# A change to a kernel

A Trainium2 kernel in raw Bass. Each change is traced through the code before it is run; then its result is given, and at the end why.

## The inputs

From the reference program:

~~~python
kernel_name = 'mk_seq_preln_d2_jaxref_r4_1a75cc'
~~~

The reference program's inputs, by name, type and shape:

~~~text
L0_attn_x: float32 [2, 1024, 1024]
L0_attn_wq: float32 [1024, 1024]
L0_attn_wk: float32 [1024, 256]
L0_attn_wv: float32 [1024, 256]
L0_attn_wo: float32 [1024, 1024]
L0_ffn_W_res: float32 [16, 1024]
L0_ffn_W_pre: float32 [4, 1024]
L0_ffn_W_post: float32 [4, 1024]
L0_ffn_H_res_base: float32 [4, 4]
L0_ffn_H_pre_base: float32 [4]
L0_ffn_H_post_base: float32 [4]
L0_ffn_gate: float32 [1]
L0_ffn_W_branch: float32 [256, 256]
L1_attn_Wq: float32 [1024, 1024]
L1_attn_Wk: float32 [1024, 256]
L1_attn_Wv: float32 [1024, 256]
L1_attn_Wo: float32 [1024, 1024]
L1_ffn_W_base: float32 [1024, 1024]
L1_ffn_b_base: float32 [1024]
L1_ffn_W_gate: float32 [8, 1024]
L1_ffn_W_thr: float32 [1024]
L1_ffn_b_thr: float32 [1]
L1_ffn_A_w: float32 [8, 16, 1024]
L1_ffn_B_w: float32 [8, 1024, 16]
~~~

## The kernel

This version passes the check below. Parts that the changes do not touch are left out, as marked.

~~~python
from contextlib import ExitStack, contextmanager
import numpy as np
import concourse.bass as bass
from concourse import mybir
F32 = mybir.dt.float32
F32R = mybir.dt.float32r
BF16 = mybir.dt.bfloat16
ALU = mybir.AluOpType
ACT = mybir.ActivationFunctionType
AX = mybir.AxisListType
P = 128
B, S, D = 2, 1024, 1024
# ... lines 13 to 16 left out
HD = 32
NG = 8
GH = 4
BANK = 512
# ... lines 21 to 29 left out
UNITS = [(qc, ki) for qc in range(NQC) for ki in range(4 * qc + 4)]
NU = len(UNITS)
DIAGONAL = [e for e, (qc, ki) in enumerate(UNITS) if ki >= 4 * qc]
CHUNK_END = [e for e, (qc, ki) in enumerate(UNITS) if ki == 4 * qc + 3]
def unit_offset(e):
    qc, ki = UNITS[e]
    return max(0, ki * P - qc * BANK)
def score_uses():
    out = []
    for qt in range(ST_):
        for kc in range(qt // 4 + 1):
            n = min(BANK, (qt + 1) * P - kc * BANK)
            m = BANK // n if BANK % n == 0 else 1
            for h in range(0, GH, m):
                out.append((qt, kc, n, tuple(range(h, h + m)), kc == qt // 4))
    return out
USES = score_uses()
SECOND_HALF = [qt for qt, *_ in USES].index(ST_ // 2)
# ... lines 48 to 55 left out
    after = {step: [] for unit in steps for step in unit}
# ... lines 57 to 82 left out
        for i in range(ST_):
            after[steps[i][0]] += [("XS", i)]
            after[steps[i][2]] += [("XN", i)]
            after[steps[i + 2][1]] += [("XT", i)]
            after[steps[i + 2][2]] += [("XC", i)] + [("XL", i + NX_AHEAD)] * (i + NX_AHEAD < ST_)
        first = [("XL", i) for i in range(NX_AHEAD)]
        for i in range(PIECES):
            after[steps[10][i * 3 // PIECES]] += [("P", "next", i)]
    order = [("ST", 0, 0), ("ST", 0, 1)] + ([("HI", 1), ("LO", 1), ("RS", 1)] if full_s else []) + first
    for unit in steps:
        for step in unit:
            order += [step] + after[step]
    return order + [("NORM", 1)]
def prologue():
    order = []
    for p in range(6):
        for c in range(2):
            for i in range(PIECES):
                order += [("P", p, c, i)]
        if p in VALUES:
            order += [("VT", p, 0), ("VT", p, 1)]
    out, k, n = [], 0, 0
    for step in order:
        out.append(step)
        if step[0] == "P" and (4, 0) <= step[1:3] <= (5, 0):
            n += 1
            while k * S_STEPS < n * len(USES) and k < len(USES):
                out.append(("S", k))
                k += 1
            if n == S_STEPS:
                out.append(("MT", 0))
    assert k == len(USES)
    return out[PIECES:]
S_STEPS = 3 * PIECES - 5
VALUES = (3, 4)
LO_ORDER = (0, 1, 2, 5)
def bank_plan(order, spare=()):
    last, plan, n, held = {}, {}, 0, None
    for step in order:
        what = step[0]
        if what == "P" and step[-1] == 0:
            held = spare[len([k for k in plan if k[0] == "P"]) % len(spare)] if spare else \
                min((0, 1), key=lambda x: last.get(x, -1))
            plan[step[:-1]] = [None, held, last.get(held, -1)]
        if what == "P" and step[-1] == PIECES - 1:
            plan[step[:-1]][0] = n
            last[held], held = n, None
            n += 1
        if what in ("S", "MT", "VT"):
            bank = min((x for x in (0, 1) if x != held), key=lambda x: last.get(x, -1))
            plan[step] = [n, bank, last.get(bank, -1)]
            last[bank] = n
            n += 1
    return plan, n
def attention(nc, sem, layer, x_in, wqkv, cos_in, sin_in, swap, oT_d):
    kT_d = nc.dram_tensor(f"kT_{layer}", (2, B, NG * HD, S), F32, kind="Internal").ap()
    q_d = nc.dram_tensor(f"q_{layer}", (2, 2, P, S), F32, kind="Internal").ap()
    m_d = nc.dram_tensor(f"rowmax_{layer}", (2, GH * ST_, P), F32, kind="Internal").ap()
    scale = 1.0 / float(np.sqrt(np.float32(HD)))
    s = {n: sem(f"a{layer}_{n}") for n in (
        "const", "table", *(f"xf{i}" for i in range(NX_BUF)), *(f"xl{i}" for i in range(NX_AHEAD)), "stats", "pow", "z_ready", "zT_ready", "zT_hi", "zT_evac",
# ... lines 144 to 150 stand in the diff
    stacked, k_stacked = [[s[f"qs{i}{c}"] for c in range(2)] for i in range(2)], (s["ks0"], s["ks1"])
    QS, KS = 3 * 16, 3 * 16
    ZT0, W0, SH0, R0, E0, PV0, AC0, N0, ST0, DMA0 = 4, 2, 1, 4, 2, 2, 2, 1, 2, 16
    pro, body, body6, body7 = prologue(), iteration(), iteration(proj=False), iteration(False, False)
    ahead7 = iteration(False, False, True)
    plan_pro, U_PRO = bank_plan(pro, spare=(2, 3, 4, 5))
    plan = {id(order): bank_plan(order)[0] for order in (body, body6, body7, ahead7)}
    U_IT, U_IT6 = bank_plan(body)[1], bank_plan(body6)[1]
    U_BATCH = U_PRO + 6 * U_IT + U_IT6 + 1
    RB = 20
    with ExitStack() as ctx:
        def sb(name, shape, dt=F32):
            return ctx.enter_context(nc.sbuf_tensor(f"a{layer}_{name}", shape, dt))
        ident = sb("ident", [P, P])
        identb = sb("identb", [P, P], BF16)
        negmask = sb("negmask", [P, P], BF16)
        ones = sb("ones", [P, HD])
        nhalf = sb("nhalf", [P, 1])
        cos = sb("cos", [P, S])
        sin = sb("sin", [P, S])
        xin = [sb(f"xin{i}", [P, D]) for i in range(2)]
        stat = [sb(f"stat{i}", [P, 2, 6]) for i in range(2)]
        mv = [sb(f"mv{i}", [P, 4]) for i in range(2)]
        xT = [sb(f"xT_{n}", [P, KC, S], F32R) for n in ("hi", "lo")]
        wraw = [sb(f"wraw{i}", [P, KC, P]) for i in range(2)]
        w = [[sb(f"w_{n}{i}", [P, KC, P], F32R) for n in ("hi", "lo")] for i in range(2)]
        rot = [sb(f"rot{i}", [P, BANK]) for i in range(2)]
        swp = [sb(f"swp{i}", [P, BANK]) for i in range(2)]
        stg = [sb(f"stg_{n}", [P, S], F32R) for n in ("hi", "lo")]
        qst = [sb(f"qst{i}", [P, GH, S], F32R) for i in range(2)]
        kst = [sb(f"kst{i}", [P, S], F32R) for i in range(2)]
        vT = sb("vT", [P, S])
        vall = sb("vall", [P, ST_, NG * HD])
        vg = [sb(f"vg{i}", [P, ST_, HD]) for i in range(2)]
        prob = [sb(f"prob{i}", [P, GH, BANK]) for i in range(2)]
        mx = sb("mx", [P, 2, GH * ST_])
        mT = sb("mT", [GH * ST_, P])
        pvs = sb("pvs", [P, BANK])
        dens = sb("dens", [P, BANK])
        oT = [sb(f"oT{i}", [P, BANK]) for i in range(2)]
        pst = ctx.enter_context(nc.psum_tensor(f"a{layer}_pst", [P, 2, 2, BANK], F32))
        psh = ctx.enter_context(nc.psum_tensor(f"a{layer}_psh", [P, 2, BANK], F32))
        ppv = ctx.enter_context(nc.psum_tensor(f"a{layer}_ppv", [P, BANK], F32))
        pden = ctx.enter_context(nc.psum_tensor(f"a{layer}_pden", [P, BANK], F32))
        xbuf = [x[:, :] for x in xin] + [p[:, 2 * i:2 * i + 2, :].rearrange("p h n -> p (h n)")
                                         for p in prob for i in range(2)]
        x_next = [x[:, :] for x in xin] + [vT[:, :], wraw[0][:, :, :].rearrange("p k n -> p (k n)")]
        mx_hq = [mx[:, i, :].rearrange("p (h q) -> p h q", q=ST_) for i in range(2)]
        block = ctx.enter_context(nc.Block())
        def bank(i):
            return psh[:, i, :] if i < 2 else pst[:, (i - 2) // 2, i % 2, :]
        def pst_banks(k, half):
            return pst[:, k % 2, half, :]
        def psh_banks(k, half):
            return psh[:, half, :]
        def batches(eng, batch):
            with eng.Fori(0, B - 1) as b:
                batch(b, False)
            batch(B - 1, True)
        def over_groups(b, eng, group, last):
            u0 = 1 + b * U_BATCH + U_PRO
            with eng.Fori(0, NG // 2 - 1) as j:
                for par in range(2):
                    group(body, b, j * 2 + par, j, par, u0 + (j * 2 + par) * U_IT)
            group(body6, b, NG - 2, NG // 2 - 1, 0, u0 + 6 * U_IT)
            group(body7 if last else ahead7, b, NG - 1, NG // 2 - 1, 1, u0 + 6 * U_IT + U_IT6)
        @block.sync
        def _(sp):
            def load_w(n, chunk, par):
                sp.wait_ge(s["w_ready"], n + 1)
                sp.dma_start(wraw[par][:, :, :], wqkv[chunk]).then_inc(w_loaded[par], 16)
            def store_k(b, p):
                sp.wait_ge(s["q_lo"], b * RB + 2 * p + 2)
                for part in range(2):
                    sp.dma_start(kT_d[part, ds(b, 1), p * P:(p + 1) * P, :].rearrange("o p n -> p (o n)"),
                                 stg[part][:, :].bitcast(F32)).then_inc(s["k_out"], 16)
            def stack_queries(u, par, c):
                cols = slice(c * BANK, (c + 1) * BANK)
                for part in range(2):
                    sp.dma_start(q_d[par, part, :, cols], stg[part][:, cols].bitcast(F32)).then_inc(s["q_out"], 16)
                sp.wait_ge(s["q_out"], (u + 1) * 32)
                for row, part in enumerate((0, 1, 0)):
                    sp.dma_start(qst[par][row * HD:(row + 1) * HD, :, cols].bitcast(F32),
                                 q_d[par, part, :, cols].rearrange("(h p) n -> p h n", p=HD))\
                        .then_inc(stacked[par][c], 16)
            def stack_keys(b, g, par):
                for row, part in enumerate((0, 0, 1)):
                    src = kT_d[part, ds(b, 1), ds(g * HD, HD), :].rearrange("o p n -> p (o n)")
                    sp.dma_start(kst[par][row * HD:(row + 1) * HD, :].bitcast(F32), src).then_inc(k_stacked[par], 16)
            def row_max(b, g, par):
                n = b * NG + g
# ... lines 242 to 248 stand in the diff
                sp.dma_start(oT_d[ds(g, 1), :, ds(b * ST_ + qc * 4, 4), :].rearrange("o p t n -> p (o t) n"),
                             oT[qc][:, :].rearrange("p (t n) -> p t n", n=P)).then_inc(o_stored[qc], 16)
            def group(order, b, g, gh, par, u):
                n = b * NG + g
                for what, k, *_ in order:
                    if what == "WL":
                        load_w(b * N_WCHUNK + g + 8, g + 8, par)
                    if what == "RS" and k == 0:
                        sp.wait_ge(s["st_ready"], ST0 + (n * NU + CHUNK_END[0]) * 2 + 2)
                        sp.wait_ge(s["q_lo"], b * RB + 4 + (g + 2) * 2 + 1)
                        stack_queries(b * 2 * NG + (g + 2) * 2, par, 0)
                    if what == "RK":
                        sp.wait_ge(s["st_ready"], ST0 + n * 2 * NU + 2 * NU)
                        sp.sem_inc(s["sp_turn"], 1)
                        stack_keys(b, g + 2, par)
                    if what == "RS" and k == 1:
                        sp.wait_ge(s["q_lo"], b * RB + 4 + (g + 1) * 2 + 2)
                        stack_queries(b * 2 * NG + (g + 1) * 2 + 1, 1 - par, 1)
                    if what == "MT":
                        row_max(b, g + 1, 1 - par)
                    if what == "NORM":
                        store_o(b, g, k)
                    if what == "XL":
                        if k == 0:
                            sp.wait_ge(s["w_ready"], W0 + (b + 1) * N_WCHUNK + 1)
                            sp.sem_inc(s["sp_turn"], 1)
                        if k >= NX_AHEAD:
                            sp.wait_ge(s["zT_ready"], ZT0 + ((b + 1) * ST_ + k - NX_AHEAD) * 2 + 2)
                            sp.sem_inc(s["sp_turn"], 1)
                        sp.dma_start(x_next[k % NX_AHEAD], x_in[ds((b + 1) * S + k * P, P), :])\
                            .then_inc(x_loaded[k % NX_AHEAD], 16)
            for credited in (s["m_out"], *o_stored):
                sp.sem_inc(credited, DMA0)
            for k in range(ST_):
                if k == NX_BUF:
                    load_w(0, 0, 0)
                    sp.dma_start(cos[:, :], cos_in).then_inc(s["table"], 16)
                    sp.dma_start(sin[:, :], sin_in).then_inc(s["table"], 16)
                    load_w(1, 1, 1)
                if k >= NX_BUF:
                    sp.wait_ge(s["zT_ready"], ZT0 + (k - NX_BUF) * 2 + 2)
                sp.dma_start(xbuf[k % NX_BUF], x_in[k * P:(k + 1) * P, :]).then_inc(x_first[k % NX_BUF], 16)
            def batch(b, last):
                sp.wait_ge(s["zT_ready"], ZT0 + (b + 1) * 2 * ST_)
                sp.sem_inc(s["sp_turn"], 1)
                for p in range(2, 8):
                    load_w(b * N_WCHUNK + p, p, p % 2)
                    if p in (2, 3):
                        store_k(b, p - 2)
                    if p in (4, 7):
                        g = p // 7
                        sp.wait_ge(s["k_out"], b * 64 + 64)
                        sp.sem_inc(s["sp_turn"], 1)
                        sp.wait_ge(s["st_ready"], ST0 + b * NG * 2 * NU)
                        sp.sem_inc(s["sp_turn"], 1)
                        if g == 1:
                            row_max(b, 0, 0)
                        stack_keys(b, g, g)
                        for c in range(2 - g):
                            sp.wait_ge(s["q_lo"], b * RB + 4 + 2 * g + c + 1)
                            stack_queries(b * 2 * NG + g * 2 + c, g, c)
                over_groups(b, sp, group, last)
            batches(sp, batch)
            for qc in range(NQC):
                sp.wait_ge(o_stored[qc], DMA0 + 16 * B * NG)
            for par in range(2):
                sp.wait_ge(w_loaded[par], 16 * (B * N_WCHUNK // 2 + 1))
        @block.gpsimd
        def _(pool):
            def reciprocal_deviation(tile, k):
                pool.wait_ge(s["stats"], tile + 1)
                pool.tensor_tensor(mv[k % 2][:, 3:4], mv[k % 2][:, 2:3], nhalf[:, :], ALU.pow).then_inc(s["pow"], 1)
            def copy_v(b, g, par):
                pool.sem_inc(s["pool_turn"], 1)
                pool.tensor_copy(vg[par][:, :, :], vall[:, :, ds(g * HD, HD)]).then_inc(s["vg_ready"], 1)
            def group(order, b, g, gh, par, u):
                n = b * NG + g
                for what, e, *half in order:
                    if what == "ST" and half == [1] and e in DIAGONAL:
                        off = unit_offset(e)
                        pool.wait_ge(s["exp_done"], E0 + (n * NU + e) * 2 + 2)
                        pool.sem_inc(s["pool_turn"], 1)
                        blk = prob[e % 2][:, :, off:off + P]
                        pool.affine_select(out=blk, in_=blk, compare_op=ALU.is_ge, fill=0.0, base=0,
                                           pattern=[[0, GH], [1, P]], channel_multiplier=-1)\
                            .then_inc(s["mask_done"], 1)
                    if what == "XS":
                        reciprocal_deviation((b + 1) * ST_ + e, e)
                if order is body:
                    pool.wait_ge(s["pv_done"], PV0 + n * NU + NU)
                    copy_v(b, g + 2, par)
            pool.memset(ident[:, :], 0.0)
            pool.memset(negmask[:, :], 0.0)
# ... lines 342 to 350 stand in the diff
                               pattern=[[-1, P]], channel_multiplier=1)
            pool.drain()
            pool.tensor_copy(identb[:, :], ident[:, :])
# ... lines 354 to 359 stand in the diff
                copy_v(b, 1, 1)
                over_groups(b, pool, group, last)
            batches(pool, batch)
        @block.scalar
        def _(act):
            def w_hi(n, half_n, par):
                act.wait_ge(w_loaded[par], half_n * 16 + 16)
                act.wait_ge(s["roped"], 2 * n + 2)
                act.activation(w[par][0][:, :, :], wraw[par][:, :, :], ACT.Copy).then_inc(s["w_hi"], 1)
            def xT_hi(tile, k, banks):
                for half in range(2):
                    act.wait_ge(s["zT_ready"], ZT0 + tile * 2 + half + 1)
                    act.activation(xT[0][:, 4 * half:4 * half + 4, k * P:(k + 1) * P],
                                   banks(k, half).rearrange("p (k n) -> p k n", n=P), ACT.Copy).then_inc(s["zT_hi"], 1)
            def part_hi(n, c):
                act.wait_ge(s["roped"], R0 + 2 * n + c + 1)
                act.activation(stg[0][:, c * BANK:(c + 1) * BANK], rot[c][:, :], ACT.Copy).then_inc(s["q_hi"], 1)
            def group(order, b, g, gh, par, u):
                n = b * NG + g
                for what, k, *part in order:
                    if what == "ST":
                        off = unit_offset(k)
                        half = part[0]
                        if half == 0:
                            act.wait_ge(s["pv_done"], n * NU + k + 1)
                        act.wait_ge(s["st_ready"], ST0 + (n * NU + k) * 2 + half + 1)
                        act.activation(prob[k % 2][:, 2 * half:2 * half + 2, off:], pst[:, half, :, off:],
                                       ACT.Exp, scale=scale).then_inc(s["exp_done"], 1)
                    if what == "PV" and part == [1] and k in CHUNK_END:
                        q = n * 2 + CHUNK_END.index(k)
                        act.wait_ge(s["pv_done"], PV0 + n * NU + k + 1)
                        act.wait_ge(s["norm_done"], q + 1)
                        act.copy(pvs[:, :], ppv[:, :]).then_inc(s["acc_copied"], 1)
                        act.copy(dens[:, :], pden[:, :]).then_inc(s["acc_copied"], 1)
                    if what == "WS":
                        w_hi(b * N_WCHUNK + g + 7, b * 6 + gh + 3 + par, 1 - par)
                    if what == "XC":
                        xT_hi((b + 1) * ST_ + k, k, psh_banks)
                    if what == "HI" and k == 0:
                        act.wait_ge(stacked[1 - par][0], (b * 4 + gh + par + 1) * QS)
                        part_hi(b * N_WCHUNK + g + 6, 0)
                    if what == "HI" and k == 1:
                        act.wait_ge(stacked[par][1], (b * 4 + gh + 1) * QS)
                        part_hi(b * N_WCHUNK + g + 5, 1)
            act.drain().then_inc(s["exp_done"], E0)
            act.drain().then_inc(s["acc_copied"], AC0)
            for k in range(ST_):
                xT_hi(k, k, pst_banks)
                if k == 1:
                    w_hi(0, 0, 0)
            def batch(b, last):
                for p in range(6):
                    w_hi(b * N_WCHUNK + p + 1, b * 6 + (p + 1) // 2, (p + 1) % 2)
                    if p == 1:
                        act.wait_ge(s["k_out"], b * 64 + 32)
                    if p == 2:
                        act.wait_ge(s["k_out"], b * 64 + 64)
                    if p == 5:
                        act.wait_ge(stacked[0][0], (b * 4 + 1) * QS)
                    if p not in VALUES:
# ... lines 420 to 424 left out
        def _(dve):
# ... lines 426 to 438 left out
                dve.wait_ge(s["pow"], tile + 1)
                dve.tensor_scalar(buf, buf, mv[k % 2][:, 0:1], mv[k % 2][:, 3:4], ALU.subtract, ALU.mult)\
                    .then_inc(s["z_ready"], 1)
            def xT_lo(tile, k, banks):
                for half in range(2):
                    dve.wait_ge(s["zT_hi"], tile * 2 + half + 1)
                    at = (slice(None), slice(4 * half, 4 * half + 4), slice(k * P, (k + 1) * P))
                    dve.tensor_tensor(xT[1][at], banks(k, half).rearrange("p (k n) -> p k n", n=P),
                                      xT[0][at].bitcast(F32), ALU.subtract).then_inc(s["zT_evac"], 1)
            def rotate(u, at, c):
                dve.drain()
                dve.wait_ge(s["sh_ready"], u + 1)
                dve.tensor_tensor(rot[c][:, :], bank(at), cos[:, c * BANK:(c + 1) * BANK], ALU.mult)
                dve.stream_shuffle(swp[c][:, :], bank(at), swap).then_inc(s["sh_free"], 1)
# ... lines 453 to 461 left out
            def maximum(u, at, k):
                qt, kc, n, heads, _ = USES[k]
                m = len(heads)
                dve.wait_ge(s["sh_ready"], u + 1)
                dve.tensor_reduce(mx_hq[kc][:, heads[0]:heads[0] + m, qt],
                                  psh[:, at, 0:m * n].rearrange("p (m n) -> p m n", n=n), AX.X, ALU.max)\
                    .then_inc(s["sh_free"], 1)
            def max_rows(u, at):
# ... lines 470 to 472 left out
                dve.tensor_copy(mT[:, :], psh[0:GH * ST_, at, 0:P]).then_inc(s["sh_free"], 1)
                dve.drain().then_inc(s["mT_ready"], 1)
            def group(order, b, g, gh, par, u):
                n = b * NG + g
                for step in order:
                    what, k = step[:2]
                    if what == "P" and step[-1] == PIECES - 1:
                        i, at, _ = plan[id(order)][step[:-1]]
                        rotate(u + i, at, 0 if k == "next" else k)
                    if what == "S":
                        i, at, _ = plan[id(order)][step]
                        maximum(u + i, at, k)
                    if what == "MT":
                        i, at, _ = plan[id(order)][step]
                        dve.drain()
                        dve.wait_ge(s["m_out"], DMA0 + (n + 1) * 16)
                        max_rows(u + i, at)
# ... lines 490 to 526 left out
            def batch(b, last):
                w_lo(b * N_WCHUNK + 1, 1)
                for step in pro:
                    what, p = step[:2]
                    if what == "P":
                        c, piece = step[2:]
                        if piece < PIECES - 1:
                            continue
                        i, at, _ = plan_pro[step[:-1]]
                        u = 1 + b * U_BATCH + i
                        if c == 0:
                            w_lo(b * N_WCHUNK + p + 1, (p + 1) % 2)
                        if p in VALUES:
                            dve.wait_ge(s["sh_ready"], u + 1)
                            dve.tensor_copy(vT[:, c * BANK:(c + 1) * BANK], bank(at)).then_inc(s["sh_free"], 1)
                            dve.drain().then_inc(s["roped"], 1)
                        else:
                            rotate(u, at, c)
                        if c == 1 and p not in VALUES:
                            for h in range(2 if p < 5 else 1):
                                part_lo(b * RB + 2 * LO_ORDER.index(p) + h, h)
                    if what == "VT":
                        i, at, _ = plan_pro[step]
                        c = step[2]
                        dve.wait_ge(s["sh_ready"], 1 + b * U_BATCH + i + 1)
                        dve.tensor_copy(vall[:, 4 * c:4 * c + 4, (p - VALUES[0]) * P:(p - VALUES[0] + 1) * P],
                                        bank(at).rearrange("p (k n) -> p k n", n=P)).then_inc(s["sh_free"], 1)
                        dve.drain().then_inc(s["v_ready"], 1)
                    if what == "S":
                        i, at, _ = plan_pro[step]
                        maximum(1 + b * U_BATCH + i, at, p)
                    if what == "MT":
                        i, at, _ = plan_pro[step]
                        dve.drain()
                        dve.wait_ge(s["m_out"], DMA0 + b * NG * 16)
                        max_rows(1 + b * U_BATCH + i, at)
                over_groups(b, dve, group, last)
            batches(dve, batch)
        @block.tensor
        def _(pe):
            def project(n, u, where, par, c, piece):
                _, at, prev = where
                if piece == 0:
                    pe.wait_ge(s["w_ready"], W0 + n + 1)
                    pe.wait_ge(s["sh_free"], SH0 + u + prev + 1)
                passes = [(k, a, x) for k in range(KC) for a, x in ((0, 0), (0, 1), (1, 0))]
                step = len(passes) // PIECES
                for i in range(piece * step, (piece + 1) * step):
                    k, a, x = passes[i]
                    mm = pe.matmul(bank(at), w[par][a][:, k, :], xT[x][:, k, c * BANK:(c + 1) * BANK],
                                   start=(i == 0), stop=(i == len(passes) - 1))
                if piece == PIECES - 1:
                    mm.then_inc(s["sh_ready"], 1)
            def x_transposes(tile, k, buf, banks, n_banks):
                pe.wait_ge(s["z_ready"], tile + 1)
                for half in range(2):
                    pe.wait_ge(s["zT_evac"], ZT0 + tile * 2 + half + 1 - n_banks)
                    for i in range(4):
                        tr = pe.transpose(banks(k, half)[:, i * P:(i + 1) * P],
                                          buf[:, (4 * half + i) * P:(4 * half + i + 1) * P], ident[:, :])
                    tr.then_inc(s["zT_ready"], 1)
            def row_scores(u, where, par, k):
                _, at, prev = where
# ... lines 590 to 597 stand in the diff
                                       start=False, stop=True, skip_group_check=True)
                mm.then_inc(s["sh_ready"], 1)
            def transpose_max(n, u, where):
                _, at, prev = where
                pe.wait_ge(s["mx_ready"], n + 1)
                pe.wait_ge(s["sh_free"], SH0 + u + prev + 1)
                pe.transpose(psh[0:GH * ST_, at, 0:P], mx[:, 0, :], ident[:, :]).then_inc(s["sh_ready"], 1)
            def group(order, b, g, gh, par, u):
                n = b * NG + g
                for step in order:
                    what, k = step[:2]
                    if what == "XT":
                        if k == 0:
                            pe.wait_ge(s["sh_free"], SH0 + u)
                            pe.sem_inc(s["pe_turn"], 1)
                        x_transposes((b + 1) * ST_ + k, k, x_next[k % NX_AHEAD], psh_banks, 2)
                    if what == "P" and k == "next":
                        if step[-1] == 0:
                            pe.wait_ge(s["zT_evac"], ZT0 + (b + 2) * 2 * ST_)
                            pe.sem_inc(s["pe_turn"], 1)
                        project((b + 1) * N_WCHUNK, u, plan[id(order)][step[:-1]], 0, 0, step[-1])
                    elif what == "P":
                        project(b * N_WCHUNK + g + 6, u, plan[id(order)][step[:-1]], par, k, step[-1])
                    if what == "S":
                        if k == 0:
                            pe.wait_ge(k_stacked[1 - par], (b * 4 + gh + par + 1) * KS)
                        if k in (0, SECOND_HALF):
                            pe.wait_ge(stacked[1 - par][int(k > 0)], (b * 4 + gh + par + 1) * QS)
                        row_scores(u, plan[id(order)][step], 1 - par, k)
                    if what == "MT":
                        transpose_max(n + 1, u, plan[id(order)][step])
                    if what == "ST":
                        qc, ki = UNITS[k]
                        half = step[2]
                        off = min(unit_offset(k), BANK // 2)
                        if k == 0 and half == 0:
# ... lines 634 to 641 stand in the diff
                        qc, ki = UNITS[k]
                        off = unit_offset(k)
                        part = step[2]
                        if part == 0:
                            if k == 0:
                                pe.wait_ge(s["vg_ready"], n + 1)
                            if k in DIAGONAL:
                                pe.wait_ge(s["mask_done"], n * len(DIAGONAL) + DIAGONAL.index(k) + 1)
                            else:
                                pe.wait_ge(s["exp_done"], E0 + (n * NU + k) * 2 + 2)
                            if ki == 0:
                                pe.wait_ge(s["acc_copied"], (n * 2 + qc) * 2 + 2)
                        acc, lhs = ((ppv, vg[par][:, ki, :]), (pden, ones[:, :]))[part]
                        for h in range(GH):
                            mm = pe.matmul(acc[h * HD:(h + 1) * HD, off:], lhs, prob[k % 2][:, h, off:],
                                           start=(ki == 0), stop=(ki == 4 * qc + 3), skip_group_check=True)
                        if part == 1:
                            mm.then_inc(s["pv_done"], 1)
            pe.wait_ge(s["const"], 1)
            pe.sem_inc(s["zT_ready"], ZT0)
            pe.sem_inc(s["pv_done"], PV0)
            pe.sem_inc(s["st_ready"], ST0)
            for k in range(ST_):
                x_transposes(k, k, xbuf[k % NX_BUF], pst_banks, 4)
                if k >= ST_ // 2:
                    if k == ST_ // 2:
                        pe.wait_ge(s["zT_evac"], ZT0 + ST_)
                    for i in range(2 * PIECES // ST_):
                        project(0, 0, (0, 0, -1), 0, 0, (k - ST_ // 2) * 2 * PIECES // ST_ + i)
            def batch(b, last):
# ... lines 672 to 677 stand in the diff
                    u = 1 + b * U_BATCH
                    if what == "P":
                        project(b * N_WCHUNK + p, u, plan_pro[step[:-1]], p % 2, step[2], step[3])
                    if what == "VT":
                        _, at, prev = plan_pro[step]
                        c = step[2]
                        if c == 0:
                            pe.wait_ge(s["roped"], R0 + (b * N_WCHUNK + p) * 2 + 2)
                        pe.wait_ge(s["sh_free"], SH0 + u + prev + 1)
                        for k in range(4):
                            tr = pe.transpose(psh[:, at, k * P:(k + 1) * P],
                                              vT[:, (4 * c + k) * P:(4 * c + k + 1) * P], ident[:, :])
                        tr.then_inc(s["sh_ready"], 1)
                    if what == "S":
                        if p == 0:
                            pe.wait_ge(k_stacked[0], (b * 4 + 1) * KS)
                        if p in (0, SECOND_HALF):
                            pe.wait_ge(stacked[0][int(p > 0)], (b * 4 + 1) * QS)
                        row_scores(u, plan_pro[step], 0, p)
                    if what == "MT":
                        transpose_max(b * NG, u, plan_pro[step])
                pe.wait_ge(s["sh_free"], SH0 + 1 + b * U_BATCH + U_PRO)
                pe.sem_inc(s["pe_turn"], 1)
                over_groups(b, pe, group, last)
            batches(pe, batch)
def output_projection(nc, sem, layer, oT_d, wo, x_in, x_out):
    s = {n: sem(f"o{layer}_{n}") for n in (
        *(f"wl{k}" for k in range(KC)), "w_hi", "w_lo", "ol0", "ol1", "o_hi", "o_lo", "x0", "x1", "mm", "sum", "st0", "st1")}
    w_loaded, o_loaded, x_loaded, stored = ([s[f"wl{k}"] for k in range(KC)], (s["ol0"], s["ol1"]), (s["x0"], s["x1"]),
                                            (s["st0"], s["st1"]))
    M0, L0, S0, DMA0 = 8, 2, 4, 16
    TURNS = NT // 4
    with ExitStack() as ctx:
        def sb(name, shape, dt=F32):
            return ctx.enter_context(nc.sbuf_tensor(f"o{layer}_{name}", shape, dt))
        wraw = [sb(f"wraw{k}", [P, D]) for k in range(KC)]
        w = [sb(f"w_{n}", [P, KC, D], F32R) for n in ("hi", "lo")]
        oraw = [sb(f"oraw{i}", [P, NG, 2 * P]) for i in range(2)]
        o = [[sb(f"o_{n}{i}", [P, NG, 2 * P], F32R) for n in ("hi", "lo")] for i in range(2)]
        xres = [sb(f"xres{i}", [P, D]) for i in range(2)]
        pout = ctx.enter_context(nc.psum_tensor(f"o{layer}_pout", [P, 2, 2, BANK], F32))
        block = ctx.enter_context(nc.Block())
        @block.sync
        def _(sp):
            def load_w(k):
                sp.dma_start(wraw[k][:, :], wo[k * P:(k + 1) * P, :]).then_inc(w_loaded[k], 16)
            def load_o(i, par):
                sp.wait_ge(s["o_lo"], i + 1)
                sp.dma_start(oraw[par][:, :, :].rearrange("p g (t n) -> p g t n", n=P),
                             oT_d[:, :, ds(i * 2, 2), :].rearrange("g p t n -> p g t n")).then_inc(o_loaded[par], 16)
            for i in range(2):
                sp.sem_inc(stored[i], DMA0)
            load_w(0)
            load_o(0, 0)
            for k in range(1, KC):
                load_w(k)
            load_o(1, 1)
            def turn(j, more):
                for q in range(4):
                    sp.wait_ge(stored[q % 2], DMA0 + (j * 2 + q // 2) * 16)
                    sp.dma_start(xres[q % 2][:, :], x_in[ds((j * 4 + q) * P, P), :]).then_inc(x_loaded[q % 2], 16)
                    if q % 2 == 1:
                        sp.wait_ge(s["sum"], S0 + (j * 4 + q) * 2)
                        sp.dma_start(x_out[ds((j * 4 + q - 1) * P, P), :], xres[0][:, :]).then_inc(stored[0], 16)
                        if more:
                            load_o(j * 2 + 2 + q // 2, q // 2)
                        sp.wait_ge(s["sum"], S0 + (j * 4 + q) * 2 + 2)
                        sp.dma_start(x_out[ds((j * 4 + q) * P, P), :], xres[1][:, :]).then_inc(stored[1], 16)
            with sp.Fori(0, TURNS - 1) as j:
                turn(j, True)
            turn(TURNS - 1, False)
            for i in range(2):
                sp.wait_ge(stored[i], DMA0 + 16 * NT // 2)
        @block.scalar
        def _(act):
            def o_hi(i, i_half, par):
                act.wait_ge(o_loaded[par], i_half * 16 + 16)
                act.wait_ge(s["mm"], M0 - 4 + i * 4)
                act.activation(o[par][0][:, :, :], oraw[par][:, :, :], ACT.Copy).then_inc(s["o_hi"], 1)
# ... lines 757 to 766 left out
        def _(dve):
# ... lines 768 to 779 left out
            def turn(j, more):
                for q in range(4):
# ... lines 782 to 786 left out
                    for half in range(2):
                        cols = slice(half * BANK, (half + 1) * BANK)
                        dve.wait_ge(s["mm"], M0 + (j * 4 + q) * 2 + half + 1)
# ... lines 790 to 795 left out
        def _(pe):
            pe.sem_inc(s["mm"], M0)
            def turn(j, first=False):
                for q in range(4):
# ... lines 800 to 807 left out
                    for products in groups:
                        pe.wait_ge(s["sum"], (j * 4 + q) * 2 + products[-1][1] + 1)
                        for i, (k, half, a, x) in enumerate(products):
                            if len(groups) == 1 and i % 6 == 0:
                                pe.wait_ge(s["w_lo"], k + 1)
                            mm = pe.matmul(pout[:, q % 2, half, :], o[par][a][:, k, (q % 2) * P:(q % 2 + 1) * P],
# ... lines 814 to 816 left out
                            if k == KC - 1 and a == 1:
                                mm.then_inc(s["mm"], 1)
# ... lines 819 to 821 left out
NS = 4
C = D // NS
NL = NS * NS + 2 * NS
SINKHORN_ITERS = 50
TAU = 0.1
def mixing_layer(nc, sem, oT_d, wo, x_in, w24, base24, gate, w_branch, x_out):
    s = {n: sem(f"h_{n}") for n in (
        "const", "small", *(f"wl{k}" for k in range(KC)), "w_hi", "w_lo", "ol0", "ol1", "o_hi", "o_lo", "x0", "x1", "mm", "sum",
# ... lines 830 to 835 left out
    with ExitStack() as ctx:
        def sb(name, shape, dt=F32):
            return ctx.enter_context(nc.sbuf_tensor(f"h_{name}", shape, dt))
# ... lines 839 to 866 left out
        pout = ctx.enter_context(nc.psum_tensor("h_pout", [P, 2, BANK], F32))
        pz = ctx.enter_context(nc.psum_tensor("h_pz", [P, 2, BANK], F32))
        plg = ctx.enter_context(nc.psum_tensor("h_plg", [P, 2, BANK], F32))
        ppre = ctx.enter_context(nc.psum_tensor("h_ppre", [P, BANK], F32))
        py = ctx.enter_context(nc.psum_tensor("h_py", [P, BANK], F32))
# ... lines 872 to 887 left out
        def _(sp):
# ... lines 889 to 897 left out
            for i in range(2):
                sp.sem_inc(x_loaded[i], DMA0)
# ... lines 900 to 933 left out
        def _(act):
            def o_hi(t, j, par):
                act.wait_ge(o_loaded[par], j * 16 + 16)
                act.wait_ge(s["mm"], 2 * t + 2)
# ... lines 938 to 977 left out
            act.wait_ge(s["mm"], M0 + 2 * NT)
# ... lines 979 to 1005 left out
        def _(dve):
# ... lines 1007 to 1019 left out
            def turn(t, j, par, first, last):
# ... lines 1021 to 1023 left out
                for half in range(2):
                    cols = x[:, ds(t, 1), half * BANK:(half + 1) * BANK].rearrange("p o n -> p (o n)")
                    dve.wait_ge(s["mm"], M0 + 2 * t + half + 1)
# ... lines 1027 to 1127 left out
        def _(pe):
            def project(t, par):
                pe.wait_ge(s["o_lo"], L0 + t + 1)
                for half in range(2):
                    pe.wait_ge(s["sum"], 2 * t + half + 1)
                    passes = [(k, a, b) for k in range(KC) for a, b in ((0, 0), (0, 1), (1, 0))]
                    for i, (k, a, b) in enumerate(passes):
                        mm = pe.matmul(pout[:, half, :], o[:, par, a, k, :], w[:, b, k, half * BANK:(half + 1) * BANK],
                                       start=(i == 0), stop=(i == len(passes) - 1))
                    mm.then_inc(s["mm"], 1)
# ... lines 1138 to 1145 left out
            def logits(t, par):
                pe.wait_ge(s["read"], t + 1)
                pe.wait_ge(s["zT"], ZT0 + 2 * t + 2)
                for k in range(KC):
                    mm = pe.matmul(plg[:, par, 0:NL], zT[par][:, k, :], w24_sb[:, k, :],
                                   start=(k == 0), stop=(k == KC - 1))
                mm.then_inc(s["logit"], 1)
            pe.wait_ge(s["const"], 1)
            pe.sem_inc(s["mm"], M0)
            pe.sem_inc(s["zT_ready"], ZR0)
            pe.sem_inc(s["logit"], LG0)
            pe.sem_inc(s["pre_ready"], PR0)
            pe.sem_inc(s["y_ready"], YR0)
            pe.sem_inc(s["mix"], MI0)
            pe.wait_ge(s["o_lo"], L0 + 1)
            for k in range(KC):
                pe.wait_ge(s["w_lo"], k + 1)
                for half in range(2):
                    for i, (a, b) in enumerate(((0, 0), (0, 1), (1, 0))):
                        mm = pe.matmul(pout[:, half, :], o[:, 0, a, k, :], w[:, b, k, half * BANK:(half + 1) * BANK],
                                       start=(k == 0 and i == 0), stop=(k == KC - 1 and i == 2),
                                       skip_group_check=True)
                    if k == KC - 1:
                        mm.then_inc(s["mm"], 1)
# ... lines 1170 to 1181 left out
            with pe.Fori(0, NT) as t:
# ... lines 1183 to 1185 left out
                for c in range(C // P):
                    for n in range(NS):
                        mm = pe.matmul(ppre[:, c * P:(c + 1) * P], z[0][:, n * C + c * P:n * C + (c + 1) * P],
                                       dg[0][:, n, :], start=(n == 0), stop=(n == NS - 1))
                mm.then_inc(s["pre_ready"], 1)
                pe.wait_ge(s["y"], t + 1)
                pe.wait_ge(s["preT"], PT0 + t + 1)
                for k in range(C // P):
                    mm = pe.matmul(py[:, 0:C], preT[:, k, :], wb[:, k, :], start=(k == 0), stop=(k == C // P - 1))
                mm.then_inc(s["y_ready"], 1)
            pe.wait_ge(s["y"], Y0 + NT)
            with pe.Fori(0, NT // 2) as j:
                for par in range(2):
                    t = j * 2 + par
                    pe.wait_ge(s["mixed"], t + 1)
                    for i in range(HALF):
                        for n in range(NS + 1):
# ... lines 1203 to 1206 left out
                            mm = pe.matmul(pout[:, par, i * C:(i + 1) * C], dg[par][:, i * (NS + 1) + n, :], rhs,
                                           start=(n == 0), stop=(n == NS), skip_group_check=True)
                    mm.then_inc(s["mix"], 1)
NE, NR = 8, 16
ER = NE * NR
NX = 256
# ... lines 1213 to 1215 left out
def expert_ffn(nc, sem, x_in, w_base, w_small, w_b, bias, b_thr, x_out):
# ... lines 1217 to 1224 left out
    with ExitStack() as ctx:
        def sb(name, shape, dt=F32):
            return ctx.enter_context(nc.sbuf_tensor(f"e_{name}", shape, dt))
# ... lines 1228 to 1247 left out
        pex = ctx.enter_context(nc.psum_tensor("e_pex", [P, 2, BANK], F32))
        pout = ctx.enter_context(nc.psum_tensor("e_pout", [P, 2, 2, BANK], F32))
# ... lines 1250 to 1261 left out
        def _(sp):
# ... lines 1263 to 1268 left out
            for q in range(4):
                sp.sem_inc(stored[q], DMA0)
# ... lines 1271 to 1297 left out
                pool.tensor_tensor(mv[par][:, 3:4], mv[par][:, 2:3], nhalf[:, :], ALU.pow).then_inc(s["pow"], 1)
# ... lines 1299 to 1427 left out
        def _(pe):
# ... lines 1429 to 1437 left out
            def products(t, par, last=False, first=False):
# ... lines 1439 to 1443 left out
                for k in range(KC):
                    for a, b in THREE:
                        mm = pe.matmul(pex[:, par, 0:NX], zT[par][a][:, k, :], wsmall[b][:, k, :],
                                       start=(n == 0), stop=(n == 3 * KC - 1))
                        n += 1
                mm.then_inc(s["ex"], 1)
# ... lines 1450 to 1467 left out
                for half in range(2):
                    for n, (a, b) in enumerate(THREE):
                        mm = pe.matmul(pout[:, par, half, :], hwT[a][:, :], wexp[b][:, half * BANK:(half + 1) * BANK],
                                       start=False, stop=(n == 2))
                    mm.then_inc(s["out"], 1)
            pe.wait_ge(s["const"], 1)
            pe.sem_inc(s["zT_ready"], ZR0)
# ... lines 1475 to 1554 left out
~~~

## The check

Each version is built for the chip and then run in the instruction-level simulator with its race detector on. The run must end, and the outputs must be finite and agree with the reference within bounds. A version can fail by a data race, a semaphore race, a deadlock, NaN or inf, wrong values, a read of memory that it has not written, or a refusal by the build. The simulator fills memory that was never written with NaN and refuses most reads of bytes that still belong to an earlier tile.

## Change 1, to the kernel above

~~~diff
--- before.py
+++ after.py
@@ -144,7 +144,7 @@
         "wl0", "wl1", "w_hi", "w_ready", "sh_ready", "sh_free", "roped", "q_hi", "q_lo", "v_ready",
         "k_out", "q_out", "qs00", "qs01", "qs10", "qs11", "ks0", "ks1", "mx_ready", "mT_ready", "m_out", "mr0", "mr1", "st_ready",
         "exp_done", "mask_done", "pv_done", "acc_copied", "norm_done", "vg_ready", "os0", "os1",
-        "pool_turn", "sp_turn", "pe_turn")}
+        "padded", "pool_turn", "sp_turn", "pe_turn")}
     x_first, x_loaded = [s[f"xf{i}"] for i in range(NX_BUF)], [s[f"xl{i}"] for i in range(NX_AHEAD)]
     w_loaded = (s["wl0"], s["wl1"])
     max_row, o_stored = (s["mr0"], s["mr1"]), (s["os0"], s["os1"])
@@ -242,7 +242,7 @@
                 sp.wait_ge(s["mT_ready"], n + 1)
                 sp.dma_start(m_d[par], mT[:, :]).then_inc(s["m_out"], 16)
                 sp.wait_ge(s["m_out"], DMA0 + n * 16 + 16)
-                sp.dma_start(qst[par][96:97, :, :].rearrange("o h n -> o (h n)").bitcast(F32),
+                sp.dma_start(qst[par][P - 1:P, :, :].rearrange("o h n -> o (h n)").bitcast(F32),
                              m_d[par].rearrange("a (o n) -> o (a n)", o=1)).then_inc(max_row[par], 16)
             def store_o(b, g, qc):
                 sp.wait_ge(s["norm_done"], N0 + (b * NG + g) * 2 + qc + 1)
@@ -342,9 +342,6 @@
             pool.memset(ones[:, :], 1.0)
             pool.memset(nhalf[:, :], -0.5)
             pool.drain()
-            for i in range(2):
-                pool.memset(kst[i][96:97, :].bitcast(F32), -1.0)
-            pool.drain()
             pool.affine_select(out=ident[:, :], in_=ident[:, :], compare_op=ALU.not_equal, fill=1.0, base=0,
                                pattern=[[-1, P]], channel_multiplier=1)
             pool.affine_select(out=negmask[:, :], in_=negmask[:, :], compare_op=ALU.is_ge, fill=MASKED, base=0,
@@ -354,6 +351,13 @@
             pool.drain().then_inc(s["const"], 1)
             for k in range(ST_):
                 reciprocal_deviation(k, k)
+            for i in range(2):
+                pool.memset(kst[i][96:P, :].bitcast(F32), -1.0)
+                pool.memset(qst[i][96:P - 1, :, :].bitcast(F32), 0.0)
+            pool.drain()
+            for i in range(2):
+                pool.memset(kst[i][96:P - 1, :].bitcast(F32), 0.0)
+            pool.drain().then_inc(s["padded"], 1)
             def batch(b, last):
                 pool.wait_ge(s["v_ready"], b * 4 + 4)
                 copy_v(b, 0, 0)
@@ -590,8 +594,8 @@
                 qt, kc, n, heads, last = USES[k]
                 pe.wait_ge(s["sh_free"], SH0 + u + prev + 1)
                 for i, h in enumerate(heads):
-                    mm = pe.matmul(psh[:, at, i * n:(i + 1) * n], qst[par][0:96, h, qt * P:(qt + 1) * P],
-                                   kst[par][0:96, kc * BANK:kc * BANK + n], start=True, stop=not last,
+                    mm = pe.matmul(psh[:, at, i * n:(i + 1) * n], qst[par][0:P - 1, h, qt * P:(qt + 1) * P],
+                                   kst[par][0:P - 1, kc * BANK:kc * BANK + n], start=True, stop=not last,
                                    skip_group_check=True)
                     if last:
                         mm = pe.matmul(psh[:, at, (i + 1) * n - P:(i + 1) * n], identb[:, :], negmask[:, :],
@@ -634,8 +638,8 @@
                             pe.wait_ge(max_row[par], (b * 4 + gh + 1) * 16)
                         pe.wait_ge(s["exp_done"], (n * NU + k) * 2 + half + 1)
                         for hh in range(2):
-                            mm = pe.matmul(pst[:, half, hh, off:], kst[par][0:97, ki * P:(ki + 1) * P],
-                                           qst[par][0:97, 2 * half + hh, qc * BANK + off:(qc + 1) * BANK],
+                            mm = pe.matmul(pst[:, half, hh, off:], kst[par][:, ki * P:(ki + 1) * P],
+                                           qst[par][:, 2 * half + hh, qc * BANK + off:(qc + 1) * BANK],
                                            start=True, stop=True)
                         mm.then_inc(s["st_ready"], 1)
                     if what == "PV":
@@ -672,6 +676,8 @@
                 pe.wait_ge(s["exp_done"], E0 + b * NG * NU * 2)
                 pe.sem_inc(s["pe_turn"], 1)
                 pe.wait_ge(s["zT_evac"], ZT0 + (b + 1) * 2 * ST_)
+                pe.sem_inc(s["pe_turn"], 1)
+                pe.wait_ge(s["padded"], 1)
                 pe.sem_inc(s["pe_turn"], 1)
                 for step in pro:
                     what, p = step[:2]
~~~

### Trace

1. The diff, hunk by hunk.
- Hunk 1 adds the semaphore `padded`.
- Hunk 2 moves the row-max DMA destination from `qst[par][96:97]` to `qst[par][127:128]`; `max_row[par]` is unchanged.
- Hunk 3 removes the early `kst[i][96:97]` memset of -1.0 and one `pool.drain()`.
- Hunk 4 adds GpSimd memsets: `kst[i][96:128]` = -1.0, `qst[i][96:127]` = 0.0, drain, `kst[i][96:127]` = 0.0, drain with `padded` +1.
- Hunk 5 widens the `row_scores` contraction from partitions 0:96 to 0:127 of `qst` and `kst`.
- Hunk 6 widens the `ST` contraction from 0:97 to all 128 partitions.
- Hunk 7 adds `pe.wait_ge(s["padded"], 1)` and one more `pe_turn` increment in the TensorE `batch`.

2. The removed block. It carried no wait and no increment. The drain after the `ones` and `nhalf` memsets stays, so `affine_select` on `ident` and `negmask` still follows a drain. `const` is still raised by `pool.drain().then_inc(s["const"], 1)`. TensorE used to get the -1.0 row through `const`; that order must now come from `padded`, tested in step 5.

3. Who writes each partition that the matmuls now read.
- `qst[par]` 0:96: `stack_queries`, rows 0, 1, 2 of `HD` = 32 each, ending at 96. Unchanged.
- `qst[par]` 96:127: the new 0.0 memset, all heads and columns, i = 0 and 1.
- `qst[par]` 127: the `row_max` DMA only. The memset `96:P - 1` stops at 126, so the two writers do not overlap.
- `kst[par]` 0:96: `stack_keys`, unchanged.
- `kst[par]` 96:128: memset -1.0, then 96:127 overwritten with 0.0. The two writes overlap, and `pool.drain()` stands between them. Partition 127 keeps -1.0.

Is an unwritten row read? `row_scores` reads 0:127, partitions 0 to 126, which excludes the max row; for the first group of batch 0 that row is unwritten when the prologue `S` steps run, and it is not touched. `ST` reads partition 127 after `pe.wait_ge(max_row[par], (b * 4 + gh + 1) * 16)`. Every byte read has a writer.

4. Values. In `row_scores` the added terms are 31 products of 0.0 × 0.0, finite because both sides are set, so the scores and maxima are as before. In `ST` rows 96 to 126 add zero and row 127 adds -1.0 × max, the term that row 96 gave. The DMA source `m_d[par]` is 32 × 128 = 4096 elements and the destination row is `GH * S` = 4096 elements, only on another partition. The arithmetic is the same sum.

5. Order of the memsets against TensorE. `padded` is raised once, on a drain; the Trainium skill's "PSUM — Partial Sum Buffer" names a drain as a valid carrier of a standalone increment because it waits until the engine is idle. TensorE waits for `padded` ≥ 1 at the top of `batch`, ahead of the loop over `pro`, where the first `row_scores` lies; `ST` comes later in `over_groups`. For b = 0 the wait needs that one increment. For b = 1 the value is still 1 and the wait passes at once. One increment exists per call of `attention`, so no two increments can meet the wait. The names carry `a{layer}_`; the body of `sem` is left out.

6. Can the new wait block for ever? GpSimd reaches the memsets after `reciprocal_deviation(k, k)` for k = 0 to 7, each waiting on `stats` ≥ k + 1. Those come from VectorE (lines left out), fed by the x loads, which for k ≥ `NX_BUF` wait on `zT_ready`. TensorE raises `zT_ready` in `x_transposes(k, k, ...)`, all eight of them before `batch`, hence before the `padded` wait. The memsets themselves wait on nothing. GpSimd's next wait, `v_ready` ≥ 4, comes after the `padded` increment. No cycle forms.

7. The extra `pe_turn` increment. No printed line waits on `pe_turn`; it only separates consecutive waits. One more per batch alters no printed count.

8. Memsets against the DMAs into the same tensors. `stack_keys` and `stack_queries` write partitions 0 to 95, disjoint from 96 to 127. The `row_max` DMA writes `qst` partition 127, disjoint from the `qst` memset, and it is also ordered behind it: `mT_ready` ← `max_rows` ← `sh_ready` from `transpose_max` ← TensorE past `padded`. The memsets run once, so no later read meets a rewrite. `xbuf` and `x_next` alias `prob`, `vT` and `wraw`, not `qst` or `kst`. No unordered overlap remains here.

9. The max row against earlier readers. Question: can `row_max(b, g + 1, 1 - par)` overwrite partition 127 while `ST` of group g - 1, same parity, still reads it? The DMA waits for `mT_ready` ≥ n + 1, which follows `transpose_max` on TensorE, issued in group g after all `ST` matmuls of group g - 1. The Trainium skill's "TensorE: Matmul & The Clock Gate" states that matmuls start and end in program order, and `qst` is the moving operand of `ST`. That chain closes it. `row_scores` never reads partition 127, so the DMA that follows it on the same parity does not collide with it.

10. Legality of the new operands.
- Memsets: GpSimd on SBUF, float32 views, start partition 96, counts 32 and 31. The removed memset had the same engine, view and start partition. The code avoids an engine access that starts at partition 127 by writing 96:128 and then 96:127.
- DMA into partition 127: a `[1, 4096]` float32 row, the partition taken from dim 0, source and destination both float32, so no cast on the SP queue.
- Matmuls: both operands start at partition 0, with contraction 127 or 128, within the 128 rows of the array; odd 97 was in use before. Output shapes, banks and `start` flags are unchanged.
- The Trainium skill does not say whether a float32r operand has a limit on contraction length, nor whether the builder accepts 127 rows. The printed lines give matching row counts on both operands and nothing beyond the tensors' 128 partitions.

11. Neighbours on GpSimd. Before the memsets stands the last `pow` into `mv`, a different tensor. Within the first loop the four memsets touch four different tensors. After them come a drain, the two `kst` memsets of 0.0, the `padded` drain, then `batch`. The cross-core warning for consecutive Pool instructions concerns reads; the memsets read nothing, and the overlapping writes are split by the drain.

12. Space. `qst` and `kst` were already `[P, ...]`, so SBUF and PSUM do not grow. One semaphore is added; the total over all phases cannot be formed from the printed lines.

13. Weighing. No fault certain on every schedule was found. The remaining possible ones are build-side: a refusal of the 127-row float32r matmul or of one more semaphore, neither supported by a printed line. The riskiest new access is TensorE's read of partitions 96 to 127 of `kst` and 96 to 126 of `qst`, written late by GpSimd; `pe.wait_ge(s["padded"], 1)` against `pool.drain().then_inc(s["padded"], 1)` closes it. The version is expected to pass.

Verdict before the run: it passes the check (chance of passing: 85 in 100).

### Result

The version failed with a data race.

~~~text
RaceCondition: Serialization hazard (Pool instruction with Q7 core 6 writing SBUF partitions 96-111 then Pool instruction with Q7 core 0 writing SBUF partitions 96-111): the earlier instruction is Pool instruction #20 and engine Pool is only synchronized with Pool instructions through #18 when the current instruction issues; two Q7 cores both reading, or both writing, the same 16 SBUF partitions at the same time can corrupt data and hang the Pool engine (seen on trn2 hardware). Make the Pool engine wait for the earlier instruction's completion before it issues the current one.
Earlier instruction:
I-695 :  PL TensorTensor wait:S[a0_stats]>=8 out=[dt.float32@a0_mv1_set+3:[[4, 128], [1, 1]]] in=[dt.float32@a0_mv1_set+2:[[4, 128], [1, 1]], dt.float32@a0_nhalf_set:[[1, 128], [1, 1]]] op=AluOpType.pow  update:S[a0_pow]++1
Current instruction:
I-696 :  PL Memset out=[dt.float32@a0_kst0_set+98304:[[1024, 32], [1, 1024]]] mode=Const constant=3212836864 
~~~

## Trying a fix

The message sets Pool instruction #20, the `pow` behind `a0_stats` >= 8, against the first new memset, on `kst[0][96:P]`; Pool is synchronized only through #18. The Q7 cores are counted from an operand's start partition. The `pow` on `mv[1]` starts at partition 0, so core 6 writes 96-111. The memset starts at partition 96, so core 0 writes 96-111. Nothing between them waits for the `pow`. Change 1 set this off by placing `pool.memset(kst[i][96:P, :].bitcast(F32), -1.0)` directly after the `reciprocal_deviation(k, k)` loop; the removed block stood between two drains. Different tensors do not help, because the hazard is two cores on the same partitions. With the memsets kept behind the loop and starting at partition 96, the repair must supply completion of the `pow` before the first memset. One `pool.drain()` after the loop does so and keeps the late placement. The later memsets share start partition 96, and the `padded` drain separates them from `copy_v`.

~~~diff
--- before.py
+++ after.py
@@ -352,4 +352,5 @@
             for k in range(ST_):
                 reciprocal_deviation(k, k)
+            pool.drain()
             for i in range(2):
                 pool.memset(kst[i][96:P, :].bitcast(F32), -1.0)
~~~

The drain completes every earlier `pow` before the core mapping changes from start partition 0 to 96, and the drain that raises `padded` covers the change back before `copy_v`. It adds no semaphore count, no space and no wait on another engine, so no deadlock. The remaining risk is a fault hidden so far: an unseen overlap in left-out lines. It has no support in the printed lines, so passing is likely. Chance of passing: 90 in 100.

The patched version passed the check.

The run confirms that the one `pool.drain()` removes the reported race and that no second fault was hidden, the 127-row contraction included; the patched version was not run on a chip. The patch cures the fault and adds no more order than that pair needs. It gives up only the overlap of the last `pow` with the first memsets, and all of change 1 stays. The printed code shows no other place to mend.

## Why change 1 failed

The rule comes from the message: two Q7 cores must not both write, or both read, the same 16 SBUF partitions at once. It counts partitions, so neither different tensors nor the absence of a read helps. The Trainium skill's "GPSIMD Engine Reference" agrees that consecutive Pool instructions are no barrier between cores. Before the change, the old `kst[i][96:97]` memsets had a drain on each side. The message reports corruption and hangs on trn2; the failing version was not run on a chip.

The trace in hindsight. Step 11 visited the pair and closed it wrongly: "Before the memsets stands the last `pow` into `mv`, a different tensor", then "The cross-core warning for consecutive Pool instructions concerns reads; the memsets read nothing". It assumed that disjoint tensors and no read make Pool neighbours safe, and did not ask which cores serve an instruction that starts at partition 96.

The removed lines showed the sign. Step 2's "It carried no wait and no increment" holds for semaphores, but it passes over the removed drain and what that drain ordered. Step 10 leaned on "the same engine, view and start partition" without comparing the drains around the old place and the new one.

Step 13 therefore ranked TensorE's read as the riskiest access, and its "The remaining possible ones are build-side" is false. The patched version passes with the `padded` wait of step 5 and the 127-row matmul of step 10 left as they were, so neither was the fault.

To carry over. When a GpSimd compute instruction is added or moved, compare the start partitions of its operands with those of its Pool neighbours. Where different cores would both write, or both read, the same 16 partitions, check for a drain or completion wait between the two instructions, even where the tensors differ. Compare the drains that surrounded it at its old place with those at the new one.
